# A change to a kernel

A Trainium2 kernel in Tile for eight cores. Each change is traced through the code before it is run; then its result is given, and at the end why.

## The inputs

From the reference program:

~~~python
kernel_name = 'mk_xattn_ffn_d1_seqx_r4_beda4d'
~~~

The reference program's inputs, by name, type and shape, before any split over the cores:

~~~text
x: bfloat16 [4, 512, 512]
ctx_1024: bfloat16 [4, 512, 256]
fside_BxSx2_0: bfloat16 [4, 512, 2]
L0_xattn_Wq: bfloat16 [512, 512]
L0_xattn_Wkv: bfloat16 [256, 1024]
L0_xattn_Wout: bfloat16 [512, 512]
L0_xattn_bout: bfloat16 [512]
L0_ffn_w1: bfloat16 [2048, 512]
L0_ffn_w2: bfloat16 [512, 2048]
L0_ffn_gamma: bfloat16 [512]
~~~

## The kernel

This version passes the check below.

~~~python
import ml_dtypes
import numpy as np
import concourse.bass as bass
import concourse.tile as tile
from concourse import mybir
from concourse.libnrt import PhysicalAddress, get_dma_mask_from_physical
F32 = mybir.dt.float32
F16 = mybir.dt.float16
BF = mybir.dt.bfloat16
ALU = mybir.AluOpType
ACT = mybir.ActivationFunctionType
AX = mybir.AxisListType
ENG = mybir.EngineType
MAGIC = 12582912.0
GROUPS = [list(range(8))]
def input_shard_spec():
    b = ("core_a", "core_b")
    e = ("core_a", "core_b", "hbm")
    return {
        "x": (b, "hbm", None),
        "ctx_1024": (b, None, None),
        "fside_BxSx2_0": (b, None, None),
        "L0_ffn_w1": (e, None),
        "L0_ffn_w2": (None, e),
    }
def _consts():
    row = np.arange(128)
    dd = np.arange(16)
    freq = 10000.0 ** (-np.arange(4) / 4.0) / (2 * np.pi)
    fr = freq[(dd % 8) // 2]
    f32c = np.zeros((128, 80), np.float32)
    f32c[:, 56], f32c[:, 57] = 1e-5, 1e-11
    f32c[:, 0:16] = fr[None, :]
    f32c[:, 16:32] = 0.25
    f32c[:, 32:48] = np.where(dd % 2 == 0, 0.5, 0.0)[None, :]
    f32c[:, 48:56] = (row // 16)[:, None] == np.arange(8)[None, :]
    return np.eye(128).astype(ml_dtypes.bfloat16), f32c
def kernel(tc, ins, outs):
    nc = tc.nc
    x, ctx, pos = ins["x"], ins["ctx_1024"], ins["fside_BxSx2_0"]
    Wq, Wkv, Wout = ins["L0_xattn_Wq"], ins["L0_xattn_Wkv"], ins["L0_xattn_Wout"]
    bout, w1, w2, gamma = ins["L0_xattn_bout"], ins["L0_ffn_w1"], ins["L0_ffn_w2"], ins["L0_ffn_gamma"]
    out = outs[0]
    identc, f32c = _consts()
    identd = nc.inline_tensor(identc, name="identc")
    f32d = nc.inline_tensor(f32c, name="f32c")
    V, P, S, T = nc.vector, nc.gpsimd, nc.scalar, nc.tensor
    with (
        tc.tile_pool(name="sb", bufs=1) as sb,
        tc.tile_pool(name="wk", bufs=2) as wk,
        tc.psum_pool(name="psq", bufs=2) as psq,
        tc.psum_pool(name="psu", bufs=2) as psu,
        tc.psum_pool(name="psm", bufs=2) as psm,
        tc.manual_schedule(engines={ENG.PE, ENG.Activation, ENG.DVE, ENG.Pool, ENG.SP}),
    ):
        def sbt(shape, dt, name):
            return sb.tile(shape, dt, name=name)
        ident = sbt([128, 128], BF, "ident")
        ident16 = sbt([128, 128], F16, "ident16")
        cst = sbt([128, 80], F32, "cst")
        pos6 = sbt([128, 6, 2], BF, "pos6")
        xt = sbt([128, 2, 512], BF, "xt")
        ct = sbt([128, 4, 256], BF, "ct")
        wq = sbt([128, 4, 512], BF, "wq")
        wk_ = sbt([128, 2, 512], BF, "wk_")
        wv = sbt([128, 2, 512], BF, "wv")
        wo = sbt([128, 4, 512], BF, "wo")
        w1s = sbt([128, 2, 512], BF, "w1s")
        w2s = sbt([128, 4, 256], BF, "w2s")
        gam = sbt([128, 512], BF, "gam")
        bo = sbt([1, 512], BF, "bo")
        wkvv = Wkv.rearrange("(c p) f -> p c f", p=128)
        wqv = Wq.rearrange("(c p) f -> p c f", p=128)
        pid = S.partition_id()
        S.dma_start(out=pos6[:, 4:6, :], in_=pos[0, bass.ds((pid % 2) * 256, 256), :].rearrange("(p t) c -> p t c", t=2))
        D = nc.sync.dma_start
        D(out=xt[:], in_=x[0].rearrange("(p t) f -> p t f", t=2))
        D(out=pos6[:, 0:4, :], in_=pos[0].rearrange("(p t) c -> p t c", t=4))
        D(out=cst[:], in_=f32d[:, :])
        D(out=ct[:], in_=ctx[0].rearrange("(p t) f -> p t f", t=4))
        D(out=ident[:], in_=identd[:, :])
        D(out=wk_[:, :, 0:256], in_=wkvv[:, :, 0:256])
        D(out=wq[:, :, 0:256], in_=wqv[:, :, 0:256])
        D(out=wv[:], in_=wkvv[:, :, 512:1024])
        D(out=wk_[:, :, 256:512], in_=wkvv[:, :, 256:512])
        D(out=wq[:, :, 256:512], in_=wqv[:, :, 256:512])
        D(out=w1s[:], in_=w1.rearrange("(c p) f -> p c f", p=128))
        D(out=w2s[:], in_=w2.rearrange("(c p) f -> p c f", p=128))
        D(out=wo[:], in_=Wout.rearrange("(c p) f -> p c f", p=128))
        D(out=bo[:], in_=bout[:].unsqueeze(0))
        D(out=gam[:], in_=gamma[:].partition_broadcast(128))
        one = sbt([128, 1], F32, "one")
        junk = sbt([128, 512], BF, "junk")
        vaug = sbt([128, 4, 32, 18], BF, "vaug")
        onesf = sbt([128, 128], F32, "onesf")
        ones1 = sbt([1, 128], BF, "ones1")
        maskb = sbt([128, 8, 128], BF, "maskb")
        warm = sbt([128, 512], BF, "warm")
        V.memset(warm[:], 0.0)
        V.memset(one[:], 0.0)
        V.memset(vaug[:, :, :, 16], 1.0)
        V.memset(ones1[:], 1.0)
        V.memset(onesf[:], 1.0)
        S.activation(junk[:, 0:1], one[:], ACT.Sin)
        tab = sbt([128, 6, 2, 16], F32, "tab")
        turns = sbt([128, 6, 2, 16], F32, "turns")
        rnd = sbt([128, 192], F32, "rnd")
        fr = cst[:, 0:16].rearrange("p (c j) -> p c j", c=2).unsqueeze(1).to_broadcast([128, 6, 2, 8])
        st = sbt([128, 6], F32, "st")
        mv = sbt([128, 2], F32, "mv")
        var = sbt([128, 2], F32, "var")
        sm1 = sbt([128, 1], F32, "sm1")
        nm1 = sbt([128, 1], F32, "nm1")
        xc = sbt([128, 2, 512], BF, "xc")
        rstd = sbt([128, 2], F32, "rstd")
        V.bn_stats(st[:], xt[:, 0, :])
        V.bn_aggr(mv[:], st[:])
        V.tensor_scalar(xc[:, 0, :], xt[:, 0, :], mv[:, 0:1], None, ALU.subtract)
        V.tensor_copy(var[:, 0:1], mv[:, 1:2])
        for s in range(2):
            V.tensor_tensor(turns[:, :, s, :].rearrange("p t (c j) -> p t c j", c=2),
                            pos6[:].unsqueeze(3).to_broadcast([128, 6, 2, 8]), fr, ALU.mult)
        tf = turns[:].rearrange("p t s d -> p t (s d)")
        V.tensor_tensor(tf, tf, cst[:, 16:48].unsqueeze(1).to_broadcast([128, 6, 32]), ALU.add)
        tf = turns[:].rearrange("p t s d -> p (t s d)")
        V.tensor_scalar(rnd[:], tf, MAGIC, MAGIC, ALU.add, ALU.subtract)
        V.tensor_tensor(rnd[:], tf, rnd[:], ALU.subtract)
        S.activation(junk[:], xt[:, 1, :], ACT.Copy, accum_out=sm1[:])
        S.activation(nm1[:], sm1[:], ACT.Copy, scale=-1.0 / 512)
        S.activation(xc[:, 1, :], xt[:, 1, :], ACT.Identity, bias=nm1[:])
        pw_ = psm.tile([128, 512], F32, name="pwarm", tag="m")
        for _ in range(8):
            T.matmul(pw_[:], lhsT=warm[:, 0:128], rhs=warm[:], start=True, stop=True)
        cT = sbt([128, 2, 512], BF, "cT")
        xT = sbt([128, 4, 256], BF, "xT")
        pc = psq.tile([128, 2, 512], BF, name="ptc", tag="L")
        for c in range(2):
            for t in range(4):
                T.transpose(pc[:, c, 128 * t : 128 * t + 128], ct[:, t, 128 * c : 128 * c + 128], ident[:])
        px = psq.tile([128, 2, 4, 128], BF, name="ptx", tag="L")
        for t in range(2):
            for c in range(4):
                T.transpose(px[:, t, c, :], xc[:, t, 128 * c : 128 * c + 128], ident[:])
        for c in range(2):
            S.copy(cT[:, c, :], pc[:, c, :])
        S.activation(tab[:].rearrange("p t s d -> p (t s d)"), rnd[:], ACT.Sin, scale=2 * np.pi)
        S.preload_act_table_set("natural_log_exp_and_others")
        for t in range(2):
            V.tensor_copy(xT[:, :, 128 * t : 128 * t + 128], px[:, t])
        lnv = sbt([128, 2], F32, "lnv")
        S.activation(junk[:], xc[:, 1, :], ACT.Square, scale=512.0**-0.5, accum_out=var[:, 1:2])
        S.activation(lnv[:], var[:], ACT.Ln, bias=cst[:, 56:57])
        S.activation(rstd[:], lnv[:], ACT.Exp, scale=-0.5)
        V.tensor_copy(maskb[:], cst[:, 48:56].unsqueeze(2).to_broadcast([128, 8, 128]))
        kT, qm = {}, {}
        hold = {}
        tabk = tab[:, 0:4]
        tabq = sbt([128, 2, 2, 16], F32, "tabq")
        def rope(a, tb, nt, dst, nm, add=V):
            av_ = a.rearrange("p t (h d) -> p t h d", d=16)
            m1 = wk.tile([128, nt, 8, 16], BF, name="m1" + nm)
            m2 = wk.tile([128, nt, 8, 16], BF, name="m2" + nm)
            V.tensor_tensor(m1[:], av_, tb[:, :, 0, :].unsqueeze(2).to_broadcast([128, nt, 8, 16]), ALU.mult)
            for s in range(2):
                V.tensor_tensor(m2[:, :, :, s::2], av_[:, :, :, 1 - s :: 2],
                                tb[:, :, 1, s::2].unsqueeze(2).to_broadcast([128, nt, 8, 8]), ALU.mult)
            add.tensor_tensor(dst, m1[:].rearrange("p t h d -> p (t h d)"), m2[:].rearrange("p t h d -> p (t h d)"), ALU.add)
        def kpe(g):
            a = psm.tile([128, 4, 128], F32, name="ka", tag="m")
            for t in range(4):
                for c in range(2):
                    T.matmul(a[:, t, :], lhsT=cT[:, c, 128 * t : 128 * t + 128], rhs=wk_[:, c, 128 * g : 128 * g + 128], start=c == 0, stop=c == 1)
            hold["ka", g] = a
            hold["k", g] = wk.tile([128, 512], BF, name="kr")
            kT[g] = sbt([128, 512], BF, f"kT{g}")
        def krope(g, lo=0, hi=4, add=V):
            rope(hold["ka", g][:, lo:hi, :], tabk[:, lo:hi], hi - lo, hold["k", g][:, 128 * lo : 128 * hi], f"k{hi - lo}", add)
        def ktr(g, E, lo=0, hi=4, pool=psm, tag="m"):
            pt = pool.tile([128, 512], BF, name="ktp", tag=tag)
            for t in range(lo, hi):
                T.transpose(pt[:, 128 * t : 128 * t + 128], hold["k", g][:, 128 * t : 128 * t + 128], ident[:])
            E(kT[g][:, 128 * lo : 128 * hi], pt[:, 128 * lo : 128 * hi])
        def qpe(g):
            a = psm.tile([128, 2, 128], F32, name="qa", tag="m")
            for t in range(2):
                for c in range(4):
                    T.matmul(a[:, t, :], lhsT=xT[:, c, 128 * t : 128 * t + 128], rhs=wq[:, c, 128 * g : 128 * g + 128], start=c == 0, stop=c == 3)
            hold["qa", g] = a
            hold["q", g] = wk.tile([128, 256], BF, name="qr")
            hold["qT", g] = wk.tile([128, 256], BF, name="qT")
            qm[g] = sbt([128, 8, 256], BF, f"qm{g}")
        def qrope(g, lo=0, hi=2, add=V):
            rope(hold["qa", g][:, lo:hi, :], tabq[:, lo:hi], hi - lo, hold["q", g][:, 128 * lo : 128 * hi], f"q{hi - lo}", add)
        def qtr(g, E, lo=0, hi=2, pool=psm, tag="m"):
            pt = pool.tile([128, 256], BF, name="qtp", tag=tag)
            for t in range(lo, hi):
                T.transpose(pt[:, 128 * t : 128 * t + 128], hold["q", g][:, 128 * t : 128 * t + 128], ident[:])
            E(hold["qT", g][:, 128 * lo : 128 * hi], pt[:, 128 * lo : 128 * hi])
        def mask(g, t, h0=0, h1=8):
            n = h1 - h0
            V.tensor_tensor(qm[g][:, h0:h1, 128 * t : 128 * t + 128],
                            hold["qT", g][:, 128 * t : 128 * t + 128].unsqueeze(1).to_broadcast([128, n, 128]),
                            maskb[:, h0:h1, :], ALU.mult)
        vps = {}
        def vpe(t2):
            a = psq.tile([128, 2, 512], F32, name="va", tag="L")
            for i in range(2):
                t = 2 * t2 + i
                for c in range(2):
                    T.matmul(a[:, i, :], lhsT=cT[:, c, 128 * t : 128 * t + 128], rhs=wv[:, c, :], start=c == 0, stop=c == 1)
                vps[t] = a[:, i, :]
        def vev(t, E):
            E(vaug[:, t, :, 0:16], vps[t].rearrange("p (h d) -> p h d", d=16))
        Lt, Pt, U = {}, {}, {}
        order = [(0, 0), (1, 0), (0, 1), (1, 1), (0, 2), (0, 3), (1, 2), (1, 3)]
        steps = [(t, g, kt) for t, g in order for kt in range(4)]
        def qk(s):
            t, g, kt = steps[s]
            L = psq.tile([128, 2, 512], F32, name="L")
            for i in range(2):
                T.matmul(L[:, i, :], lhsT=kT[g][:, 128 * kt : 128 * kt + 128],
                         rhs=qm[g][:, 4 * i : 4 * i + 4, 128 * t : 128 * t + 128], start=True, stop=True)
            Lt[s] = L
        def ex(s):
            p = wk.tile([128, 8, 128], BF, name="Pt", bufs=3)
            S.activation(p[:].rearrange("p h q -> p (h q)"), Lt[s][:].rearrange("p a b -> p (a b)"), ACT.Exp, scale=0.25)
            Pt[s] = p
        def av(s):
            t, g, kt = steps[s]
            if kt == 0:
                U[t, g] = psu.tile([128, 8, 17], F32, name="U")
            for h in range(8):
                T.matmul(U[t, g][:, h, :], lhsT=Pt[s][:, h, :], rhs=vaug[:, kt, 8 * g + h, 0:17],
                         start=(kt == 0 and h == 0), stop=kt == 3, skip_group_check=True)
        an = sbt([128, 2, 512], BF, "an")
        aT = sbt([128, 4, 256], BF, "aT")
        def norm(t, g):
            u = U[t, g]
            rc = wk.tile([128, 8], F32, name="rc")
            V.reciprocal(rc[:], u[:, :, 16])
            V.tensor_tensor(an[:, t, 128 * g : 128 * g + 128].rearrange("p (h d) -> p h d", d=16), u[:, :, 0:16],
                            rc[:].unsqueeze(2).to_broadcast([128, 8, 16]), ALU.mult)
        def atr(t, g0, g1, E):
            pt = psm.tile([128, g1 - g0, 128], BF, name="atp", tag="m")
            for g in range(g0, g1):
                T.transpose(pt[:, g - g0, :], an[:, t, 128 * g : 128 * g + 128], ident[:])
            E(aT[:, g0:g1, 128 * t : 128 * t + 128], pt[:])
        W = {}
        def wsum():
            ab = sbt([128, 2], F32, "ab")
            V.tensor_reduce(ab[:, 0:1], w1s[:].rearrange("p a b -> p (a b)"), AX.X, ALU.add, apply_absolute_value=True)
            V.tensor_reduce(ab[:, 1:2], w2s[:].rearrange("p a b -> p (a b)"), AX.X, ALU.add, apply_absolute_value=True)
            aball = sbt([128, 8, 2], F32, "aball")
            with tc.collective(replica_groups=GROUPS, shared_outs=[aball[:]], sems=1) as cc:
                (recv,) = cc.sems
                inc = cc.remote_dma_broadcast_einops(aball[:], ab[:], remote_sem=recv, repeat="R p f -> S p R f")
                cc.wait_inc(recv, inc, acquire=[aball[:]])
            W["aball"] = aball
        mean = sbt([128, 2], F32, "mean")
        mean127 = sbt([128, 2], F32, "mean127")
        sc = sbt([128, 2], F32, "sc")
        lim = sbt([128, 2, 2], F32, "lim")
        part = sbt([128, 2], F32, "part")
        def wpart():
            V.tensor_reduce(part[:], W["aball"][:].rearrange("p r f -> p f r"), AX.X, ALU.add)
        def wscale():
            pt = psm.tile([128, 2], F32, name="ptot", tag="m")
            T.matmul(pt[:], lhsT=onesf[:], rhs=part[:], start=True, stop=True)
            V.tensor_scalar(mean[:], pt[:], 1.0 / (2048 * 512), 1e-5, ALU.mult, ALU.max)
            V.reciprocal(sc[:], mean[:])
            V.tensor_scalar(mean127[:], mean[:], 1.0 / 127.0, None, ALU.mult)
            for j, f in enumerate((1.25, -1.25)):
                V.tensor_scalar(lim[:, j, :], mean[:], f, None, ALU.mult)
        def wclip(i):
            w = (w1s if i == 0 else w2s)[:].rearrange("p a b -> p (a b)")
            c = wk.tile([128, 1024], BF, name="wc", bufs=1)
            r = wk.tile([128, 1024], F16, name="wr")
            V.tensor_scalar(c[:], w, lim[:, 0, i : i + 1], lim[:, 1, i : i + 1], ALU.min, ALU.max)
            V.tensor_scalar(r[:], c[:], sc[:, i : i + 1], 1536.0, ALU.mult, ALU.add)
            W["r", i] = r
            W["t", i] = sbt([128, 1024], BF, f"wt{i}")
        def wtr(i, h, E):
            pt = psm.tile([128, 512], F16, name="pw", tag="m")
            r = W["r", i]
            for j in range(4):
                if i == 0:
                    c, o = 2 * h + j // 2, j % 2
                    src = r[:, 512 * o + 128 * c : 512 * o + 128 * c + 128]
                else:
                    src = r[:, 256 * j + 128 * h : 256 * j + 128 * h + 128]
                T.transpose(pt[:, 128 * j : 128 * j + 128], src, ident16[:])
            V.tensor_scalar(W["t", i][:, 512 * h : 512 * h + 512], pt[:], 1536.0, None, ALU.subtract)
        def wsend(i):
            ev = sbt([128, 8, 1024], BF, f"wt{i}all")
            with tc.collective(replica_groups=GROUPS, shared_outs=[ev[:]], sems=1) as cc:
                (recv,) = cc.sems
                inc = cc.remote_dma_broadcast_einops(ev[:], W["t", i][:], remote_sem=recv, repeat="R p f -> S p R f")
                cc.wait_inc(recv, inc, acquire=[ev[:]])
            W["all", i] = ev
        y2 = sbt([128, 2, 512], BF, "y2")
        F = {}
        def wouta(t):
            a = psm.tile([128, 512], F32, name="wo_ps", tag="m")
            T.matmul(a[:], lhsT=ident[:], rhs=xt[:, t, :], start=True, stop=False)
            T.matmul(a[:], lhsT=ones1[:], rhs=bo[:], start=False, stop=False)
            F["y1p", t] = a
        def woutb(t, g):
            T.matmul(F["y1p", t][:], lhsT=aT[:, g, 128 * t : 128 * t + 128], rhs=wo[:, g, :], start=False, stop=g == 3)
        def ln2a(t):
            a = F["y1p", t]
            y1 = sbt([128, 512], F32, f"y1_{t}")
            F["y1", t] = y1
            s6 = sbt([128, 6], F32, f"s6{t}")
            m2 = sbt([128, 2], F32, f"m2v{t}")
            lv = sbt([128, 1], F32, f"lv{t}")
            sinv = sbt([128, 1], F32, f"sinv{t}")
            V.bn_stats(s6[:], a[:])
            V.bn_aggr(m2[:], s6[:])
            F["ln", t] = m2, lv, sinv
        def ln2b(t):
            a, y1 = F["y1p", t], F["y1", t]
            m2, lv, sinv = F["ln", t]
            S.activation(lv[:], m2[:, 1:2], ACT.Ln, bias=cst[:, 57:58], scale=1.0 + 1e-6)
            S.activation(sinv[:], lv[:], ACT.Exp, scale=-0.5)
            S.copy(y1[:], a[:])
            gz = sbt([128, 512], F32, f"gz{t}")
            V.scalar_tensor_tensor(gz[:], a[:], m2[:, 0:1], gam[:], ALU.subtract, ALU.mult)
            am = sbt([128, 1], F32, f"am{t}")
            V.tensor_reduce(am[:], gz[:], AX.X, ALU.max, apply_absolute_value=True)
            A = sbt([128, 1], F32, f"A{t}")
            rA = sbt([128, 1], F32, f"rA{t}")
            dq = sbt([128, 1], F32, f"dq{t}")
            V.tensor_scalar(A[:], am[:], sinv[:], 1e-5, ALU.mult, ALU.max)
            V.reciprocal(rA[:], A[:])
            V.scalar_tensor_tensor(rA[:], rA[:], 127.0, sinv[:], ALU.mult, ALU.mult)
            zq = sbt([128, 512], F16, f"zq{t}")
            V.tensor_scalar(zq[:], gz[:], rA[:], 1536.0, ALU.mult, ALU.add)
            V.tensor_scalar(dq[:], A[:], mean127[:, 0:1], None, ALU.mult)
            F["zq", t], F["dq", t] = zq, dq
        def ztr(t):
            pt = psm.tile([128, 4, 128], F16, name="ptz", tag="m")
            for c in range(4):
                T.transpose(pt[:, c, :], F["zq", t][:, 128 * c : 128 * c + 128], ident16[:])
            zT = sbt([128, 4, 128], BF, f"zT{t}")
            V.tensor_scalar(zT[:], pt[:], 1536.0, None, ALU.subtract)
            F["zT", t] = zT
            F["hh", t] = sbt([128, 2048], BF, f"hh{t}")
            F["hm", t] = sbt([128, 4], F32, f"hm{t}")
            F["hq", t] = sbt([128, 2048], F16, f"hq{t}")
            F["hT", t] = sbt([128, 16, 128], BF, f"hT{t}")
        def ffn1(t, b):
            w1v = W["all", 0][:].rearrange("p r (c o) -> p r c o", c=4)
            a = psq.tile([128, 2, 512], F32, name="hp", tag="L")
            for i in range(2):
                for c in range(4):
                    T.matmul(a[:, i, :], lhsT=F["zT", t][:, c, :], rhs=w1v[:, 4 * b + 2 * i : 4 * b + 2 * i + 2, c, :], start=c == 0, stop=c == 3)
            F["hp", t, b] = a
        def gelu(t, b):
            for i in range(2):
                o = 1024 * b + 512 * i
                S.activation(F["hh", t][:, o : o + 512], F["hp", t, b][:, i, :], ACT.Gelu, scale=F["dq", t][:])
        def hmax(t, b):
            for i in range(2):
                o = 1024 * b + 512 * i
                V.tensor_reduce(F["hm", t][:, 2 * b + i : 2 * b + i + 1], F["hh", t][:, o : o + 512], AX.X, ALU.max, apply_absolute_value=True)
        def hquant(t):
            hh, hm, hq = F["hh", t], F["hm", t], F["hq", t]
            A2 = sbt([128, 1], F32, f"A2{t}")
            rA2 = sbt([128, 1], F32, f"rA2{t}")
            dq2 = sbt([128, 1], F32, f"dq2{t}")
            V.tensor_reduce(A2[:], hm[:], AX.X, ALU.max)
            V.tensor_scalar(A2[:], A2[:], 1.0 / 127.0, 1e-5 / 127.0, ALU.mult, ALU.max)
            V.reciprocal(rA2[:], A2[:])
            for b in range(4):
                V.tensor_scalar(hq[:, 512 * b : 512 * b + 512], hh[:, 512 * b : 512 * b + 512], rA2[:], 1536.0, ALU.mult, ALU.add)
            V.tensor_scalar(dq2[:], A2[:], mean[:, 1:2], None, ALU.mult)
            F["dq2", t] = dq2
        def htr(t, b):
            pt = psm.tile([128, 4, 128], F16, name="pth", tag="m")
            for c in range(4):
                T.transpose(pt[:, c, :], F["hq", t][:, 128 * (4 * b + c) : 128 * (4 * b + c) + 128], ident16[:])
            dst = F["hT", t][:, 4 * b : 4 * b + 4, :]
            if b % 2 == 0:
                S.activation(dst, pt[:], ACT.Copy, bias=-1536.0)
            else:
                V.tensor_scalar(dst, pt[:], 1536.0, None, ALU.subtract)
        def ffn2(t, b):
            w2v = W["all", 1][:].rearrange("p r (c o) -> p r c o", c=2)
            if b == 0:
                F["acc", t] = psu.tile([128, 512], F32, name="acc", tag="U")
            for c in range(4 * b, 4 * b + 4):
                T.matmul(F["acc", t][:], lhsT=F["hT", t][:, c, :], rhs=w2v[:, c // 2, c % 2, :], start=c == 0, stop=c == 15)
        def yout(t):
            V.scalar_tensor_tensor(y2[:, t, :], F["acc", t][:], F["dq2", t][:], F["y1", t][:], ALU.mult, ALU.add)
        gall = sbt([128, 8, 2, 512], BF, "gall")
        P.memset(gall[:], 0.0)
        def to_rank0(arm):
            base = arm.logical - arm.logical % 8
            pas = [p for p in map(PhysicalAddress.from_phys, range(arm.pa.phys // 8 * 8, arm.pa.phys // 8 * 8 + 8))]
            rank = {p.to_logical() - base: p for p in pas}
            return arm.logical % 8, rank, lambda r: get_dma_mask_from_physical(rank[r].phys, rank[0].phys)
        def send(cc, i, whole, slot, src):
            for arm in tc.SwitchCoreId([ENG.Pool], n=128):
                me, rank, mask = to_rank0(arm)
                if me == 0:
                    cc.wait_entry_barrier(synchronizes=[whole])
                    cc.wait_inc(cc.sems[i], sum(mask(r).bit_count() for r in range(1, 8)), acquire=[whole])
                else:
                    cc.remote_dma(slot(me), src, remote_sem=cc.sems[i], pid=rank[0].pnc, routing_id=rank[0].rid, dma_engine_mask=mask(me))
        vc = V.tensor_copy
        kpe(0)
        qpe(0)
        vpe(0)
        vpe(1)
        krope(0, 0, 2)
        for t in range(2):
            V.tensor_scalar(tabq[:, t], tab[:, 4 + t], rstd[:, t : t + 1], None, ALU.mult)
        qrope(0, 0, 1)
        vev(0, S.copy)
        vev(1, S.copy)
        ktr(0, S.copy, 0, 2, psu, "U")
        qtr(0, S.copy, 0, 1, psu, "U")
        krope(0, 2, 4)
        mask(0, 0, 0, 4)
        mask(0, 0, 4, 8)
        vev(2, S.copy)
        vev(3, S.copy)
        ktr(0, S.copy, 2, 4, psu, "U")
        kpe(1)
        qrope(0, 1, 2)
        V.tensor_copy(ident16[:], ident[:])
        L = lambda f, *a: (lambda: f(*a))
        beside = {
            0: [L(qtr, 0, vc, 1, 2), L(mask, 0, 1), L(krope, 1)],
            1: [L(qpe, 1), L(qrope, 1)],
            4: [L(ktr, 1, vc), L(kpe, 2)],
            5: [L(qtr, 1, vc), L(mask, 1, 0), L(norm, 0, 0), L(mask, 1, 1), L(krope, 2, 0, 4, P)],
            6: [L(qpe, 2), L(qrope, 2, 0, 2, P)],
            7: [wsum],
            8: [L(norm, 1, 0)],
            9: [L(ktr, 2, vc), L(kpe, 3)],
            10: [L(qtr, 2, vc), L(mask, 2, 0), L(mask, 2, 1), L(krope, 3, 0, 4, P)],
            11: [L(qpe, 3), L(qrope, 3, 0, 2, P), L(norm, 0, 1)],
            13: [wpart],
            15: [wscale, L(ktr, 3, vc)],
            16: [L(qtr, 3, vc), L(mask, 3, 0), L(mask, 3, 1), L(norm, 1, 1), L(wclip, 0), L(wclip, 1)],
            19: [L(wtr, 0, 0, 0)],
            20: [L(wtr, 0, 1, 0), L(wsend, 0), L(norm, 0, 2)],
            21: [L(wtr, 1, 0, 0)],
            22: [L(wtr, 1, 1, 0), L(wsend, 1)],
            23: [L(atr, 0, 0, 3, vc), L(wouta, 0)],
            24: [L(woutb, 0, 0), L(norm, 0, 3)],
            25: [L(woutb, 0, 1)],
            26: [L(woutb, 0, 2), L(atr, 0, 3, 4, vc)],
            27: [L(woutb, 0, 3), L(ln2a, 0)],
            28: [L(norm, 1, 2)],
            29: [L(ln2b, 0)],
            30: [L(atr, 1, 0, 3, vc), L(wouta, 1), L(woutb, 1, 0), L(woutb, 1, 1), L(woutb, 1, 2)],
        }
        qk(0)
        qk(1)
        for s in range(32):
            ex(s)
            if s + 2 < 32:
                qk(s + 2)
            av(s)
            for f in beside.get(s, ()):
                f()
        norm(1, 3)
        ztr(0)
        atr(1, 3, 4, vc)
        woutb(1, 3)
        for b in range(2):
            ffn1(0, b)
        ln2a(1)
        ln2b(1)
        S.activation(junk[:, 0:1], one[:], ACT.Gelu)
        gelu(0, 0)
        gelu(0, 1)
        ztr(1)
        hmax(0, 0)
        hmax(0, 1)
        hquant(0)
        for b in range(2):
            ffn1(1, b)
            gelu(1, b)
            hmax(1, b)
        for b in range(2):
            htr(0, b)
            ffn2(0, b)
        hquant(1)
        for b in range(2, 4):
            htr(0, b)
            ffn2(0, b)
        yout(0)
        for b in range(4):
            htr(1, b)
            ffn2(1, b)
        yout(1)
        with tc.collective(replica_groups=GROUPS, shared_outs=[gall[:]], sems=1) as cc:
            send(cc, 0, gall[:], lambda r: gall[:, r], y2[:])
        ov = out[:].flatten_outer_dims().rearrange("(r p t) f -> p r t f", r=8, t=2)
        nc.sync.dma_start(out=ov[:, 0:1], in_=y2[:].unsqueeze(1))
        nc.sync.dma_start(out=ov[:, 1:4], in_=gall[:, 1:4])
        nc.sync.dma_start(out=ov[:, 4:8], in_=gall[:, 4:8])
~~~

## The check

Each version is built for the chip and then run in the instruction-level simulator with its race detector on. The run must end, and the outputs must be finite and agree with the reference within bounds. A version can fail by a data race, a semaphore race, a deadlock, NaN or inf, wrong values, a read of memory that it has not written, or a refusal by the build. The simulator fills memory that was never written with NaN and refuses most reads of bytes that still belong to an earlier tile. Tile gives a tile its slot at its first write; tiles of one tag take their slots in the order in which the code first writes them, while other ready work may be reordered; a deadlock over slots is found when the kernel is built.

## Change 1, to the kernel above

~~~diff
--- before.py
+++ after.py
@@ -48,13 +48,17 @@
     with (
         tc.tile_pool(name="sb", bufs=1) as sb,
         tc.tile_pool(name="wk", bufs=2) as wk,
-        tc.psum_pool(name="psq", bufs=2) as psq,
-        tc.psum_pool(name="psu", bufs=2) as psu,
-        tc.psum_pool(name="psm", bufs=2) as psm,
+        tc.psum_pool(name="psq", bufs=3) as psq,
+        tc.psum_pool(name="psu", bufs=1) as psu,
+        tc.psum_pool(name="psm", bufs=1) as psm,
         tc.manual_schedule(engines={ENG.PE, ENG.Activation, ENG.DVE, ENG.Pool, ENG.SP}),
     ):
         def sbt(shape, dt, name):
             return sb.tile(shape, dt, name=name)
+        M = psm.tile([128, 512], F32, name="M")
+        Ub = psu.tile([128, 512], F32, name="Ub")
+        def mh(i, dt, n):
+            return M[:, 256 * i : 256 * i + 256].bitcast(dt)[:, 0:n]
         ident = sbt([128, 128], BF, "ident")
         ident16 = sbt([128, 128], F16, "ident16")
         cst = sbt([128, 80], F32, "cst")
@@ -128,7 +132,7 @@
         S.activation(junk[:], xt[:, 1, :], ACT.Copy, accum_out=sm1[:])
         S.activation(nm1[:], sm1[:], ACT.Copy, scale=-1.0 / 512)
         S.activation(xc[:, 1, :], xt[:, 1, :], ACT.Identity, bias=nm1[:])
-        pw_ = psm.tile([128, 512], F32, name="pwarm", tag="m")
+        pw_ = psq.tile([128, 512], F32, name="pwarm", tag="L")
         for _ in range(8):
             T.matmul(pw_[:], lhsT=warm[:, 0:128], rhs=warm[:], start=True, stop=True)
         cT = sbt([128, 2, 512], BF, "cT")
@@ -165,8 +169,8 @@
                 V.tensor_tensor(m2[:, :, :, s::2], av_[:, :, :, 1 - s :: 2],
                                 tb[:, :, 1, s::2].unsqueeze(2).to_broadcast([128, nt, 8, 8]), ALU.mult)
             add.tensor_tensor(dst, m1[:].rearrange("p t h d -> p (t h d)"), m2[:].rearrange("p t h d -> p (t h d)"), ALU.add)
-        def kpe(g):
-            a = psm.tile([128, 4, 128], F32, name="ka", tag="m")
+        def kpe(g, a=None):
+            a = M[:].rearrange("p (t f) -> p t f", t=4) if a is None else a
             for t in range(4):
                 for c in range(2):
                     T.matmul(a[:, t, :], lhsT=cT[:, c, 128 * t : 128 * t + 128], rhs=wk_[:, c, 128 * g : 128 * g + 128], start=c == 0, stop=c == 1)
@@ -175,13 +179,13 @@
             kT[g] = sbt([128, 512], BF, f"kT{g}")
         def krope(g, lo=0, hi=4, add=V):
             rope(hold["ka", g][:, lo:hi, :], tabk[:, lo:hi], hi - lo, hold["k", g][:, 128 * lo : 128 * hi], f"k{hi - lo}", add)
-        def ktr(g, E, lo=0, hi=4, pool=psm, tag="m"):
-            pt = pool.tile([128, 512], BF, name="ktp", tag=tag)
+        def ktr(g, E, lo=0, hi=4):
+            pt = mh(0, BF, 512)
             for t in range(lo, hi):
                 T.transpose(pt[:, 128 * t : 128 * t + 128], hold["k", g][:, 128 * t : 128 * t + 128], ident[:])
             E(kT[g][:, 128 * lo : 128 * hi], pt[:, 128 * lo : 128 * hi])
-        def qpe(g):
-            a = psm.tile([128, 2, 128], F32, name="qa", tag="m")
+        def qpe(g, a=None):
+            a = M[:, 256:512].rearrange("p (t f) -> p t f", t=2) if a is None else a
             for t in range(2):
                 for c in range(4):
                     T.matmul(a[:, t, :], lhsT=xT[:, c, 128 * t : 128 * t + 128], rhs=wq[:, c, 128 * g : 128 * g + 128], start=c == 0, stop=c == 3)
@@ -191,8 +195,8 @@
             qm[g] = sbt([128, 8, 256], BF, f"qm{g}")
         def qrope(g, lo=0, hi=2, add=V):
             rope(hold["qa", g][:, lo:hi, :], tabq[:, lo:hi], hi - lo, hold["q", g][:, 128 * lo : 128 * hi], f"q{hi - lo}", add)
-        def qtr(g, E, lo=0, hi=2, pool=psm, tag="m"):
-            pt = pool.tile([128, 256], BF, name="qtp", tag=tag)
+        def qtr(g, E, lo=0, hi=2):
+            pt = mh(1, BF, 256)
             for t in range(lo, hi):
                 T.transpose(pt[:, 128 * t : 128 * t + 128], hold["q", g][:, 128 * t : 128 * t + 128], ident[:])
             E(hold["qT", g][:, 128 * lo : 128 * hi], pt[:, 128 * lo : 128 * hi])
@@ -228,7 +232,8 @@
         def av(s):
             t, g, kt = steps[s]
             if kt == 0:
-                U[t, g] = psu.tile([128, 8, 17], F32, name="U")
+                i = s // 4 % 2
+                U[t, g] = Ub[:, 136 * i : 136 * i + 136].rearrange("p (h d) -> p h d", d=17)
             for h in range(8):
                 T.matmul(U[t, g][:, h, :], lhsT=Pt[s][:, h, :], rhs=vaug[:, kt, 8 * g + h, 0:17],
                          start=(kt == 0 and h == 0), stop=kt == 3, skip_group_check=True)
@@ -241,10 +246,13 @@
             V.tensor_tensor(an[:, t, 128 * g : 128 * g + 128].rearrange("p (h d) -> p h d", d=16), u[:, :, 0:16],
                             rc[:].unsqueeze(2).to_broadcast([128, 8, 16]), ALU.mult)
         def atr(t, g0, g1, E):
-            pt = psm.tile([128, g1 - g0, 128], BF, name="atp", tag="m")
+            if g0 == 3:
+                pt = Ub[:, 272:336].bitcast(BF).rearrange("p (g q) -> p g q", g=1)
+            else:
+                pt = mh(0, BF, 128 * (g1 - g0)).rearrange("p (g q) -> p g q", q=128)
             for g in range(g0, g1):
                 T.transpose(pt[:, g - g0, :], an[:, t, 128 * g : 128 * g + 128], ident[:])
-            E(aT[:, g0:g1, 128 * t : 128 * t + 128], pt[:])
+            E(aT[:, g0:g1, 128 * t : 128 * t + 128], pt)
         W = {}
         def wsum():
             ab = sbt([128, 2], F32, "ab")
@@ -264,9 +272,9 @@
         def wpart():
             V.tensor_reduce(part[:], W["aball"][:].rearrange("p r f -> p f r"), AX.X, ALU.add)
         def wscale():
-            pt = psm.tile([128, 2], F32, name="ptot", tag="m")
-            T.matmul(pt[:], lhsT=onesf[:], rhs=part[:], start=True, stop=True)
-            V.tensor_scalar(mean[:], pt[:], 1.0 / (2048 * 512), 1e-5, ALU.mult, ALU.max)
+            pt = M[:, 0:2]
+            T.matmul(pt, lhsT=onesf[:], rhs=part[:], start=True, stop=True)
+            V.tensor_scalar(mean[:], pt, 1.0 / (2048 * 512), 1e-5, ALU.mult, ALU.max)
             V.reciprocal(sc[:], mean[:])
             V.tensor_scalar(mean127[:], mean[:], 1.0 / 127.0, None, ALU.mult)
             for j, f in enumerate((1.25, -1.25)):
@@ -280,7 +288,7 @@
             W["r", i] = r
             W["t", i] = sbt([128, 1024], BF, f"wt{i}")
         def wtr(i, h, E):
-            pt = psm.tile([128, 512], F16, name="pw", tag="m")
+            pt = mh(h, F16, 512)
             r = W["r", i]
             for j in range(4):
                 if i == 0:
@@ -289,7 +297,7 @@
                 else:
                     src = r[:, 256 * j + 128 * h : 256 * j + 128 * h + 128]
                 T.transpose(pt[:, 128 * j : 128 * j + 128], src, ident16[:])
-            V.tensor_scalar(W["t", i][:, 512 * h : 512 * h + 512], pt[:], 1536.0, None, ALU.subtract)
+            V.tensor_scalar(W["t", i][:, 512 * h : 512 * h + 512], pt, 1536.0, None, ALU.subtract)
         def wsend(i):
             ev = sbt([128, 8, 1024], BF, f"wt{i}all")
             with tc.collective(replica_groups=GROUPS, shared_outs=[ev[:]], sems=1) as cc:
@@ -297,10 +305,10 @@
                 inc = cc.remote_dma_broadcast_einops(ev[:], W["t", i][:], remote_sem=recv, repeat="R p f -> S p R f")
                 cc.wait_inc(recv, inc, acquire=[ev[:]])
             W["all", i] = ev
-        y2 = sbt([128, 2, 512], BF, "y2")
+        y2 = [sbt([128, 512], BF, f"y2{t}") for t in range(2)]
         F = {}
         def wouta(t):
-            a = psm.tile([128, 512], F32, name="wo_ps", tag="m")
+            a = M
             T.matmul(a[:], lhsT=ident[:], rhs=xt[:, t, :], start=True, stop=False)
             T.matmul(a[:], lhsT=ones1[:], rhs=bo[:], start=False, stop=False)
             F["y1p", t] = a
@@ -338,11 +346,11 @@
             V.tensor_scalar(dq[:], A[:], mean127[:, 0:1], None, ALU.mult)
             F["zq", t], F["dq", t] = zq, dq
         def ztr(t):
-            pt = psm.tile([128, 4, 128], F16, name="ptz", tag="m")
+            pt = mh(1, F16, 512).rearrange("p (c q) -> p c q", c=4)
             for c in range(4):
                 T.transpose(pt[:, c, :], F["zq", t][:, 128 * c : 128 * c + 128], ident16[:])
             zT = sbt([128, 4, 128], BF, f"zT{t}")
-            V.tensor_scalar(zT[:], pt[:], 1536.0, None, ALU.subtract)
+            V.tensor_scalar(zT[:], pt, 1536.0, None, ALU.subtract)
             F["zT", t] = zT
             F["hh", t] = sbt([128, 2048], BF, f"hh{t}")
             F["hm", t] = sbt([128, 4], F32, f"hm{t}")
@@ -376,30 +384,37 @@
             V.tensor_scalar(dq2[:], A2[:], mean[:, 1:2], None, ALU.mult)
             F["dq2", t] = dq2
         def htr(t, b):
-            pt = psm.tile([128, 4, 128], F16, name="pth", tag="m")
+            if b == 0:
+                F["pth", t] = psq.tile([128, 16, 128], F16, name="pth", tag="L")
+            pt = F["pth", t][:, 4 * b : 4 * b + 4, :]
             for c in range(4):
                 T.transpose(pt[:, c, :], F["hq", t][:, 128 * (4 * b + c) : 128 * (4 * b + c) + 128], ident16[:])
             dst = F["hT", t][:, 4 * b : 4 * b + 4, :]
             if b % 2 == 0:
-                S.activation(dst, pt[:], ACT.Copy, bias=-1536.0)
+                S.activation(dst, pt, ACT.Copy, bias=-1536.0)
             else:
-                V.tensor_scalar(dst, pt[:], 1536.0, None, ALU.subtract)
-        def ffn2(t, b):
+                V.tensor_scalar(dst, pt, 1536.0, None, ALU.subtract)
+        def ffn2(t, b, lo=0, hi=512):
             w2v = W["all", 1][:].rearrange("p r (c o) -> p r c o", c=2)
-            if b == 0:
-                F["acc", t] = psu.tile([128, 512], F32, name="acc", tag="U")
+            if b == 0 and lo == 0:
+                F["acc", t] = psq.tile([128, 2, 512], F32, name="acc", tag="L")
             for c in range(4 * b, 4 * b + 4):
-                T.matmul(F["acc", t][:], lhsT=F["hT", t][:, c, :], rhs=w2v[:, c // 2, c % 2, :], start=c == 0, stop=c == 15)
-        def yout(t):
-            V.scalar_tensor_tensor(y2[:, t, :], F["acc", t][:], F["dq2", t][:], F["y1", t][:], ALU.mult, ALU.add)
-        gall = sbt([128, 8, 2, 512], BF, "gall")
-        P.memset(gall[:], 0.0)
+                T.matmul(F["acc", t][:, lo // 256, 0 : hi - lo], lhsT=F["hT", t][:, c, :], rhs=w2v[:, c // 2, c % 2, lo:hi], start=c == 0, stop=c == 15)
+        def yout(t, lo=0, hi=512):
+            V.scalar_tensor_tensor(y2[t][:, lo:hi], F["acc", t][:, lo // 256, 0 : hi - lo], F["dq2", t][:], F["y1", t][:, lo:hi], ALU.mult, ALU.add)
+        pieces = [(0, 0, 512), (1, 0, 256), (1, 256, 512)]
+        gall = [sbt([128, 8, hi - lo], BF, f"gall{i}") for i, (t, lo, hi) in enumerate(pieces)]
+        for g_ in gall:
+            P.memset(g_[:], 0.0)
         def to_rank0(arm):
             base = arm.logical - arm.logical % 8
             pas = [p for p in map(PhysicalAddress.from_phys, range(arm.pa.phys // 8 * 8, arm.pa.phys // 8 * 8 + 8))]
             rank = {p.to_logical() - base: p for p in pas}
             return arm.logical % 8, rank, lambda r: get_dma_mask_from_physical(rank[r].phys, rank[0].phys)
-        def send(cc, i, whole, slot, src):
+        ov = out[:].flatten_outer_dims().rearrange("(r p t) f -> p r t f", r=8, t=2)
+        def send(cc, i):
+            t, lo, hi = pieces[i]
+            whole, slot, src = gall[i][:], lambda r: gall[i][:, r, :], y2[t][:, lo:hi]
             for arm in tc.SwitchCoreId([ENG.Pool], n=128):
                 me, rank, mask = to_rank0(arm)
                 if me == 0:
@@ -408,8 +423,9 @@
                 else:
                     cc.remote_dma(slot(me), src, remote_sem=cc.sems[i], pid=rank[0].pnc, routing_id=rank[0].rid, dma_engine_mask=mask(me))
         vc = V.tensor_copy
-        kpe(0)
-        qpe(0)
+        kq0 = psq.tile([128, 2, 512], F32, name="kq0", tag="L")
+        kpe(0, kq0[:, 0].rearrange("p (t f) -> p t f", t=4))
+        qpe(0, kq0[:, 1, 0:256].rearrange("p (t f) -> p t f", t=2))
         vpe(0)
         vpe(1)
         krope(0, 0, 2)
@@ -417,89 +433,89 @@
             V.tensor_scalar(tabq[:, t], tab[:, 4 + t], rstd[:, t : t + 1], None, ALU.mult)
         qrope(0, 0, 1)
         vev(0, S.copy)
+        ktr(0, S.copy, 0, 2)
+        qtr(0, S.copy, 0, 1)
         vev(1, S.copy)
-        ktr(0, S.copy, 0, 2, psu, "U")
-        qtr(0, S.copy, 0, 1, psu, "U")
         krope(0, 2, 4)
         mask(0, 0, 0, 4)
         mask(0, 0, 4, 8)
+        ktr(0, S.copy, 2, 4)
         vev(2, S.copy)
         vev(3, S.copy)
-        ktr(0, S.copy, 2, 4, psu, "U")
-        kpe(1)
         qrope(0, 1, 2)
         V.tensor_copy(ident16[:], ident[:])
         L = lambda f, *a: (lambda: f(*a))
         beside = {
-            0: [L(qtr, 0, vc, 1, 2), L(mask, 0, 1), L(krope, 1)],
-            1: [L(qpe, 1), L(qrope, 1)],
-            4: [L(ktr, 1, vc), L(kpe, 2)],
-            5: [L(qtr, 1, vc), L(mask, 1, 0), L(norm, 0, 0), L(mask, 1, 1), L(krope, 2, 0, 4, P)],
-            6: [L(qpe, 2), L(qrope, 2, 0, 2, P)],
-            7: [wsum],
+            0: [L(qtr, 0, vc, 1, 2), L(mask, 0, 1)],
+            1: [L(kpe, 1), L(krope, 1)],
+            2: [L(qpe, 1), L(qrope, 1)],
+            4: [L(ktr, 1, vc), L(qtr, 1, vc), L(mask, 1, 0)],
+            5: [L(norm, 0, 0), L(mask, 1, 1)],
+            6: [L(kpe, 2), L(krope, 2, 0, 4, P)],
+            7: [L(qpe, 2), L(qrope, 2, 0, 2, P), wsum],
             8: [L(norm, 1, 0)],
-            9: [L(ktr, 2, vc), L(kpe, 3)],
-            10: [L(qtr, 2, vc), L(mask, 2, 0), L(mask, 2, 1), L(krope, 3, 0, 4, P)],
-            11: [L(qpe, 3), L(qrope, 3, 0, 2, P), L(norm, 0, 1)],
-            13: [wpart],
-            15: [wscale, L(ktr, 3, vc)],
-            16: [L(qtr, 3, vc), L(mask, 3, 0), L(mask, 3, 1), L(norm, 1, 1), L(wclip, 0), L(wclip, 1)],
-            19: [L(wtr, 0, 0, 0)],
-            20: [L(wtr, 0, 1, 0), L(wsend, 0), L(norm, 0, 2)],
-            21: [L(wtr, 1, 0, 0)],
-            22: [L(wtr, 1, 1, 0), L(wsend, 1)],
-            23: [L(atr, 0, 0, 3, vc), L(wouta, 0)],
-            24: [L(woutb, 0, 0), L(norm, 0, 3)],
-            25: [L(woutb, 0, 1)],
-            26: [L(woutb, 0, 2), L(atr, 0, 3, 4, vc)],
-            27: [L(woutb, 0, 3), L(ln2a, 0)],
+            10: [L(ktr, 2, vc)],
+            11: [L(qtr, 2, vc), L(mask, 2, 0), L(mask, 2, 1)],
+            12: [L(kpe, 3), L(krope, 3, 0, 4, P)],
+            13: [L(qpe, 3), L(norm, 0, 1), L(qrope, 3, 0, 2, P), wpart],
+            15: [L(ktr, 3, vc)],
+            16: [L(qtr, 3, vc), L(mask, 3, 0), L(mask, 3, 1)],
+            17: [wscale, L(norm, 1, 1), L(wclip, 0), L(wclip, 1)],
+            19: [L(wtr, 0, 0, 0), L(wtr, 0, 1, 0), L(wsend, 0)],
+            20: [L(norm, 0, 2)],
+            21: [L(wtr, 1, 0, 0), L(wtr, 1, 1, 0), L(wsend, 1)],
+            24: [L(norm, 0, 3)],
+            25: [L(atr, 0, 0, 4, vc)],
+            26: [L(wouta, 0), L(woutb, 0, 0), L(woutb, 0, 1)],
+            27: [L(woutb, 0, 2), L(woutb, 0, 3), L(ln2a, 0)],
             28: [L(norm, 1, 2)],
             29: [L(ln2b, 0)],
-            30: [L(atr, 1, 0, 3, vc), L(wouta, 1), L(woutb, 1, 0), L(woutb, 1, 1), L(woutb, 1, 2)],
+            31: [L(ztr, 0), L(atr, 1, 0, 3, vc), L(wouta, 1)] + [L(woutb, 1, g) for g in range(3)],
         }
-        qk(0)
-        qk(1)
+        for s in range(3):
+            qk(s)
         for s in range(32):
             ex(s)
-            if s + 2 < 32:
-                qk(s + 2)
+            if s + 3 < 32:
+                qk(s + 3)
             av(s)
             for f in beside.get(s, ()):
                 f()
-        norm(1, 3)
-        ztr(0)
-        atr(1, 3, 4, vc)
-        woutb(1, 3)
-        for b in range(2):
-            ffn1(0, b)
-        ln2a(1)
-        ln2b(1)
-        S.activation(junk[:, 0:1], one[:], ACT.Gelu)
-        gelu(0, 0)
-        gelu(0, 1)
-        ztr(1)
-        hmax(0, 0)
-        hmax(0, 1)
-        hquant(0)
-        for b in range(2):
-            ffn1(1, b)
-            gelu(1, b)
-            hmax(1, b)
-        for b in range(2):
-            htr(0, b)
-            ffn2(0, b)
-        hquant(1)
-        for b in range(2, 4):
-            htr(0, b)
-            ffn2(0, b)
-        yout(0)
-        for b in range(4):
-            htr(1, b)
-            ffn2(1, b)
-        yout(1)
-        with tc.collective(replica_groups=GROUPS, shared_outs=[gall[:]], sems=1) as cc:
-            send(cc, 0, gall[:], lambda r: gall[:, r], y2[:])
-        ov = out[:].flatten_outer_dims().rearrange("(r p t) f -> p r t f", r=8, t=2)
-        nc.sync.dma_start(out=ov[:, 0:1], in_=y2[:].unsqueeze(1))
-        nc.sync.dma_start(out=ov[:, 1:4], in_=gall[:, 1:4])
-        nc.sync.dma_start(out=ov[:, 4:8], in_=gall[:, 4:8])
+        with tc.collective(replica_groups=GROUPS, shared_outs=[g_[:] for g_ in gall], sems=3) as cc:
+            norm(1, 3)
+            atr(1, 3, 4, vc)
+            woutb(1, 3)
+            ln2a(1)
+            ln2b(1)
+            for b in range(2):
+                ffn1(0, b)
+            S.activation(junk[:, 0:1], one[:], ACT.Gelu)
+            gelu(0, 0)
+            gelu(0, 1)
+            ztr(1)
+            hmax(0, 0)
+            hmax(0, 1)
+            hquant(0)
+            for b in range(2):
+                ffn1(1, b)
+                gelu(1, b)
+                hmax(1, b)
+            for b in range(4):
+                htr(0, b)
+            hquant(1)
+            for b in range(4):
+                ffn2(0, b)
+            yout(0)
+            send(cc, 0)
+            for b in range(4):
+                htr(1, b)
+            for h in range(2):
+                for b in range(4):
+                    ffn2(1, b, 256 * h, 256 * h + 256)
+                yout(1, 256 * h, 256 * h + 256)
+                send(cc, 1 + h)
+        D(out=ov[:, 0, 0], in_=y2[0][:])
+        D(out=ov[:, 1:8, 0], in_=gall[0][:, 1:8])
+        for h in range(2):
+            D(out=ov[:, 0, 1, 256 * h : 256 * h + 256], in_=y2[1][:, 256 * h : 256 * h + 256])
+            D(out=ov[:, 1:8, 1, 256 * h : 256 * h + 256], in_=gall[1 + h][:, 1:8])
~~~

### Trace

1. Hunks in order.
   - Pools: psq 3 buffers, psu 1, psm 1. M and Ub become permanent one-bank tiles; `mh(i, dt, n)` views half of M.
   - pwarm moves to psq tag L.
   - kpe, qpe, ktr, qtr: write M or a given AP.
   - av: U is a 136-column piece of Ub. atr: M, or Ub columns 272:336.
   - wscale, wtr, wouta, ztr: M.
   - y2 becomes two tiles.
   - htr: one two-bank pth per t in tag L. ffn2: acc in tag L, with a column range. yout: column range.
   - gall: three tiles. send: takes its piece by index.
   - Prologue: kq0 in tag L. beside is rescheduled, qk runs three ahead, and the tail sits inside a three-semaphore collective. Output uses six DMAs.

2. PSUM space. Tag L's largest tile is [128,2,512] F32, two banks; pth is 16*128*2 = 4096 bytes, also two. 3*2 + 1 + 1 = 8 banks, which is exactly the PSUM. gall is 8192 + 4096 + 4096 = 16384 bytes as before, and y2 is still 2048. Fits.

3. Does tag L deadlock? First writes, in this order: pwarm, ptc, ptx, kq0, va, va, L0, L1, L2.
   - kq0 follows pwarm's matmuls. The va tiles wait for the cT and xT copies, both earlier in S and V order.
   - L0, L1 and L2 need the slots of kq0 and the two va tiles: the last kq0 reader, `qrope(0, 1, 2)`, is traced before `qk(s)` and needs no later PE work. The last va readers, vev 0 to 3, are also earlier.
   - In the loop `qk(s + 3)` needs the slot of step s's L, freed by `ex(s)`, issued just before it. PE then runs `av(s)`. At s=15, L18 takes L15's slot; at s=28, L31 takes L28's. No cycle.

4. Tail of tag L: hp(0,0) takes L29's slot, hp(0,1) L30's, hp(1,0) L31's, hp(1,1) hp(0,0)'s, pth0 hp(0,1)'s, acc0 hp(1,0)'s, pth1 hp(1,1)'s, acc1 pth0's. The releases are ex(29), ex(30), ex(31), gelu(0,0), gelu(0,1), gelu(1,0), gelu(1,1) and the htr(0,*) evacuations. Each is traced before the tile that needs it and none waits for that tile. Closed.

5. Are kT and qm ready before their first qk?
   - qk(4), (1,0), is issued at s=1; mask(0,1) is in beside 0.
   - qk(8), (0,1), is issued at s=5; `L(ktr, 1, vc), L(qtr, 1, vc), L(mask, 1, 0)` is in beside 4.
   - qk(12) is issued at s=9; mask(1,1) is in beside 5.
   - qk(16), (0,2), is issued at s=13; ktr 2 is in 10, qtr and masks in 11.
   - qk(20), (0,3), is issued at s=17; ktr 3 is in 15, masks in 16.
   - qk(24) and qk(28) use masks of 11 and 16.
   All writers are traced first, the closest by one step.

6. M's values: is any overwritten in trace order before its reader?
   - Prologue: ktr(0) uses fp32 columns 0:256 as 512 bf16, qtr(0) uses 256:512; each has its copy directly behind.
   - kpe(1) at 1 fills M and krope(1) reads it at once; qpe(1) at 2 then overwrites 256:512. ktr(1) and qtr(1) come at 4, after qrope(1).
   - g=2: kpe and krope at 6, qpe and qrope at 7, ktr at 10, qtr at 11. g=3: 12, 13, 15, 16. wscale's M[:,0:2] is at 17; wtr at 19 and 21.
   - atr(0,0,4) at 25 is copied before wouta(0) at 26.
   Dependencies on one tile order the rewrites, and same-bank pairs on two engines within a tensor are serialized too. The shared bank therefore costs waiting, not a collision.

7. Does some start=True clear an open group in M? wouta(0) opens at 26 and woutb(0,3) closes at 27; PE runs only qk (tag L) and av (Ub) in between. ln2b(0) reads M at 29, and the next writer is ztr(0) at 31. Then atr(1,0,3) and its copy precede wouta(1), which stays open across `atr(1, 3, 4, vc)`. A 2-byte transpose clears its bank's bits, which would break the sum if it targeted M, but the `g0 == 3` branch sends it to Ub. woutb(1,3) adds correctly. ztr(1) follows ln2b(1)'s reads.

8. Ub halves. Unit 0 uses 0:136, unit 1 136:272, unit 2 0:136. av(4) starts with h=0 and clears the whole bank's bits while unit 0 has not been normalised. Is unit 0 lost? The Trainium skill's PSUM page says first_mm clears bits, not data, and unit 0's last matmul was av(3). Columns for h=1..7 of the new unit are then clear and overwrite, and kt=1..3 add.
   Norms against rewrites: unit 0 read at 5, rewritten at 8; unit 1 at 8 and 12; unit 2 at 13 and 16; unit 3 at 17 and 20; unit 4 at 20 and 24; unit 5 at 24 and 28. Units 6 and 7 are read at 28 and after the loop. All in time.

9. Views. 256 fp32 columns are 512 two-byte elements, and 64 columns are the 128 elements of one atr. Transpose outputs match BF or F16 inputs, with unit steps and even lengths, so pairs fall in aligned words. V and S may read two-byte PSUM. No GpSimd instruction gets a PSUM operand: P's adds read only m1 and m2.

10. New tail data paths. `F["zT", 0]` is made in beside 31, after ln2b(0) at 29; hh and hm are named there too. ffn1(0,b) follows. pth b=0,1 share bank 0 and b=2,3 bank 1; only transposes go there, so nothing accumulates. The S and V evacuations in one bank are serialized.
    acc1 is allocated at b=0, lo=0; half 0 is written to [:,0,0:256] and half 1 to [:,1,0:256], separate banks, and yout uses the same `lo // 256`. For t=0 both use [:,0,0:512]. w2v's o axis is 512, so both slices are in bounds.

11. Collective. `sems=3` and send(0), send(1), send(2) each use their own semaphore, so one piece's increments cannot satisfy another's wait. The count is still the sum of seven mask bit counts. Each gall piece is memset before the collective opens. yout(0) precedes send(0), and each half of y2[1] is written before its send; the second yout touches columns disjoint from the first send's source.
    Rank 0's Pool blocks in send(0), but Pool owes nothing to the remaining compute, and peers do not need rank 0's later work. No wait cycle shows. `wait_entry_barrier` is called three times, once per piece with its own `synchronizes`; its body is not printed, nor is any rule on compute inside the context. This remains a residual risk.

12. Outputs: `ov[:, 0, 0]` is [128,512] against y2[0]; `ov[:, 1:8, 0]` is [128,7,512] against gall[0][:,1:8]; the halves are [128,256] and [128,7,256]. Together they cover every r, t and column once. gall reads follow the acquire on rank 0 and the memset elsewhere.

13. Weighing: no fault follows from the printed lines. The riskiest new access is the transpose during wouta(1)'s open group, closed by `pt = Ub[:, 272:336]...`; next is the repeated entry barrier, which the printed lines cannot settle. The forecast is a pass.

Verdict before the run: it passes the check (chance of passing: 77 in 100).

### Result

The version passed the check.

## Why change 1 passed

A near version read memory that it had not written, or went out of bounds:

~~~text
concourse.bass_interp.WorkerFailure: Worker process crashed during simulation: 1 (exit code 1), 2 (exit code 1), 3 (exit code 1), 4 (exit code 1), 5 (exit code 1), 6 (exit code 1), 7 (exit code 1), 8 (exit code 1)
Worker 1 raised RuntimeError: Attempt to read data for sbuf tensor qm1_386 (id: 75) accessed memory that's uninitialized
(The other workers' errors are in this exception's `raised`, and on stderr.)
~~~

From that version to this one:

~~~diff
--- before.py
+++ after.py
@@ -450,6 +450,6 @@
             1: [L(kpe, 1), L(krope, 1)],
             2: [L(qpe, 1), L(qrope, 1)],
-            4: [L(ktr, 1, vc)],
-            5: [L(qtr, 1, vc), L(mask, 1, 0), L(norm, 0, 0), L(mask, 1, 1)],
+            4: [L(ktr, 1, vc), L(qtr, 1, vc), L(mask, 1, 0)],
+            5: [L(norm, 0, 0), L(mask, 1, 1)],
             6: [L(kpe, 2), L(krope, 2, 0, 4, P)],
             7: [L(qpe, 2), L(qrope, 2, 0, 2, P), wsum],
~~~

The tightest place is the new qk lead. The loop runs `ex(s)`, then `qk(s + 3)`, then `av(s)`, and only then `beside[s]`. At s=5 this issues qk(8), and `steps[8]` is t=0, g=1, kt=0, so it reads `qm[1]` columns 0:128 and `kT[1]`. Whatever writes them must stand in beside 4 or earlier. The line that keeps it right is `4: [L(ktr, 1, vc), L(qtr, 1, vc), L(mask, 1, 0)]`.

The near version had only ktr(1) at 4, and put `L(qtr, 1, vc), L(mask, 1, 0)` at 5, behind qk(8) in the code. No write of `qm[1]` then preceded that read, so no dependency could hold the matmul back. Its message names `qm1_386` as uninitialized, which fits; the message names no instruction, but only qk reads `qm[1]`, and qk(8) is the one such read that stands ahead of mask(1,0) in that version's code.

mask(1,1) may stay at 5, since qk(12), its first reader, is issued at s=9. The rule comes from the code: a read placed before its write in the code takes what is there. With the older lead of two, qk(8) was issued at s=6, so mask(1,0) at 5 sufficed.

On a chip. No chip run of this version is shown, and a pass in the simulator leaves that open.

The trace in hindsight. Step 5 decided it: it sets qk(8) at s=5 against mask(1,0) in beside 4.

Step 6 is false where it says "qtr(0) uses 256:512": `mh(1, BF, 256)` is 256 two-byte elements, fp32 columns 256:384; its conclusion stands.

Step 11 is false where it says "Rank 0's Pool blocks in send(0)" so far as `cc.wait_inc` goes. That call only declares the count and holds no engine; rank 0's later reads of gall wait for it.

Step 11 also left `wait_entry_barrier` and compute inside the collective open, their bodies not being printed. The result settles both for the simulator only. The recounted PSUM total (8 banks) and Ub rewrite steps agree with the code.

To carry over. When a software-pipelined loop looks one step further ahead, recount for every side job whose result the look-ahead reads the trip at which that first read is now issued, and check that the writer stands ahead of it in the code.
